# A change to a kernel

A Trainium2 kernel in raw Bass. Each change is traced through the code before it is run; then its result is given, and at the end why.

## The inputs

The reference program's inputs, by name, type and shape:

~~~text
x: float32 [16, 128, 256]
ctx_1024: float32 [16, 128, 256]
L0_attn_Wq: float32 [256, 1024]
L0_attn_Wk: float32 [256, 1024]
L0_attn_Wv: float32 [256, 1024]
L0_attn_Wg: float32 [256, 1024]
L0_attn_Wo: float32 [1024, 256]
L0_xattn_W: float32 [256, 256]
L0_ffn_gate_w: float32 [8, 256]
L0_ffn_down_w: float32 [8, 64, 256]
L0_ffn_down_b: float32 [8, 64]
L0_ffn_up_w: float32 [8, 256, 64]
L0_ffn_up_b: float32 [8, 256]
~~~

## The kernel

This version passes the check below. Parts that the changes do not touch are left out, as marked.

~~~python
from contextlib import ExitStack
import numpy as np
import concourse.bass as bass
from concourse import mybir
P = 128
F32 = mybir.dt.float32
F32R = mybir.dt.float32r
I32 = mybir.dt.int32
U32 = mybir.dt.uint32
ALU = mybir.AluOpType
ACT = mybir.ActivationFunctionType
AX = mybir.AxisListType.X
LN_EPS = 1e-5
NORM_EPS = 1e-12
TOPW_EPS = 1e-8
LEVELS = 7
BLOCK = 32
OUTER = LEVELS - 1
INNER = 5
def shape_constants(sequences):
    ident = np.eye(P, dtype=np.float32)
    s = np.arange(P)[:, None] % BLOCK
# ... lines 23 to 25 left out
    owned = np.stack([np.tile(m, (1, sequences)) for m in owned], axis=1).astype(np.float32)
    experts = np.broadcast_to(np.arange(8, dtype=np.float32), (P, 8)).copy()
    return ident, owned, experts
def decoder_kernel(nc, x, ctx, ctxT, wq, wk, wv, wg, wo, xwT, gateT, downT, down_b, up, up_b,
                   ident_c, owned_c, experts_c, out):
    B, T, D = x.shape
    H = wq.shape[1] // P
    KC = D // P
    GB = 4
    NG = B // GB
    N = GB * T
    E = gateT.shape[1]
    EJ = downT.shape[1] // P
    assert T == P and D == 256 and N == 512 and E == 8
    with ExitStack() as stack:
        def sb(name, shape, dt=F32):
            return stack.enter_context(nc.sbuf_tensor(name, shape, dt))
        def bank(name):
            return stack.enter_context(nc.psum_tensor(name, [P, 512], F32))
        def sem(name):
            return stack.enter_context(nc.semaphore(name))
        HI, LO = 0, 1
# ... lines 48 to 56 left out
        ident = sb("ident", [P, P])
        N_IN = GB * BLOCK
# ... lines 59 to 74 left out
        alpha = sb("alpha", [P, 2, N])
# ... lines 76 to 89 left out
        x_mid = sb("x_mid", [P, GB, D])
        xnT2 = sb("xnT2", [P, KC, N])
# ... lines 92 to 94 left out
        probs = sb("probs", [P, GB, T])
        prob_sum = sb("prob_sum", [P, GB])
        prob_rsum = sb("prob_rsum", [P, GB])
        probsT = sb("probsT", [P, GB, T])
# ... lines 99 to 110 left out
        weight_col = sb("weight_col", [P, EJ, GB])
        weightT = sb("weightT", [E, GB, T])
        hidden = sb("hidden", [P, EJ, N])
# ... lines 114 to 129 left out
        tail_mm = (sem("tail_mm0"), sem("tail_mm1"))
        tail_free = (sem("tail_free0"), sem("tail_free1"))
# ... lines 132 to 137 left out
        ln_stat, ln_var, ln_out = sem("ln_stat"), sem("ln_var"), sem("ln_out")
        ln_rstd, rnorm_set, x_res_set = sem("ln_rstd"), sem("rnorm_set"), sem("x_res_set")
        row_stat, max_set, pooled_set, gate_max_set, logits_set, small, weighted = (
            sem(n) for n in ("row_stat", "max_set", "pooled_set", "gate_max_set", "logits_set", "small", "weighted"))
        (XT0, XT1, WO0, WO1, X2T0, X2T1, SCORES, PT, AV0, AV1, X3T0, X3T1,
         GATE, H0, H1, H2, H3, WT, UP0, UP1, KEY0, KEY1) = range(22)
        def fills(i, f):
            if isinstance(i, int) and i == 0:
                return 0 if f <= XT1 else 1
            return 11 * i - 9 + f // 2 - (1 if isinstance(i, int) and i == NG else 0)
        def norms_done(i, k):
            if isinstance(i, int) and i == 0:
                return 0
            return 3 * i - 2 + k - (1 if isinstance(i, int) and i == NG else 0)
        def positive(engine, s, value):
            if not isinstance(value, int) or value > 0:
                engine.wait_ge(s, value)
        def view(tensor, start, dims):
            whole = tensor[:]
            return bass.AP(whole.tensor, whole.offset + start, [list(whole.ap[0])] + dims)
        N_W, N_C = 16 * 7, 16 * 3
        block = stack.enter_context(nc.Block())
        @block.sync
        def _(sp):
# ... lines 162 to 170 left out
            for dst, src in ((ident, ident_c), (owned, owned_c), (experts, experts_c)):
                sp.dma_start(dst[:], src).then_inc(c_in, 16)
            for dst, src, s in ((stage_g, wg, wg_in), (stage_q, wq, wq_in), (stage_k, wk, wk_in), (stage_v, wv, wv_in)):
                sp.dma_start(dst.rearrange("p (c n) -> p c n", c=KC), src.rearrange("(c p) n -> p c n", p=P)).then_inc(s, 16)
# ... lines 175 to 189 left out
            def body(i, last):
                sp.wait_ge(tail_mm[1], fills(i, XT1))
                load_ctxT(i)
                if not last:
                    sp.wait_ge(x_res_set, i + 1)
                    sp.wait_ge(ln_out, norms_done(i, 0) + 1)
                    load_x(i + 1)
                sp.wait_ge(tail_mm[1], fills(i, AV1) + 1)
                load_ctx(i)
                store(i)
# ... lines 200 to 205 left out
        def _(pool):
# ... lines 207 to 211 left out
            def ln_power(i, k):
                pool.wait_ge(ln_var, norms_done(i, k) + 1)
                positive(pool, ln_out, norms_done(i, k))
                nc.gpsimd.tensor_tensor(rstd[:], var_eps[:], neg_half[:, 0:GB], ALU.pow).then_inc(ln_rstd, 1)
# ... lines 216 to 222 left out
            def reciprocal_norms(n, par):
# ... lines 224 to 227 left out
                nc.gpsimd.tensor_tensor(rnorm[:, par].rearrange("p a b -> p (a b)"),
                                        norm_sq[:].rearrange("p a b -> p (a b)"), neg_half[:],
                                        ALU.pow).then_inc(rnorm_set, 1)
            def q_decayed(n, par):
                pool.wait_ge(q_set, n + 1)
                pool.wait_ge(alpha_set, n + 1)
                if not (isinstance(n, int) and n < 2):
                    pool.wait_ge(level_mm, LEVELS * (n - 1))
                nc.gpsimd.tensor_tensor(qk_dec[:, par, 0], q_raw[:, par], alpha[:, par], ALU.mult).then_inc(level0_set, 1)
            def v_scaled(i, h):
                n, par = i * H + h, h % 2
                pool.wait_ge(v_raw_set, i * H + h // 2 * 2 + 2)
                pool.wait_ge(rnorm_set, n + 1)
                if not (isinstance(n, int) and n < 2):
                    pool.wait_ge(o_mm, n - 1)
                nc.gpsimd.tensor_tensor(v_sb[:, par], v_raw[:, h // 2 % 2, :, par],
                                        rnorm[:, par, 1].unsqueeze(2).broadcast_to([P, GB, P]),
                                        ALU.mult).then_inc(v_set, 1)
            def body(i, tail):
                ln_power(i, 0)
                q_decayed(i * H, 0)
                reciprocal_norms(i * H, 0)
                v_scaled(i, 0)
                keep_x(i)
                for h in range(H):
                    if tail and h == 0:
                        ln_power(i, 1)
                    if tail and h == 3:
                        ln_power(i, 2)
                    if h < H - 1:
                        q_decayed(i * H + h + 1, (h + 1) % 2)
                        reciprocal_norms(i * H + h + 1, (h + 1) % 2)
                        v_scaled(i, h + 1)
            body(0, False)
            with pool.Fori(1, NG) as i:
                body(i, True)
            ln_power(NG, 1)
            ln_power(NG, 2)
        @block.scalar
        def _(act):
            def head_in(n, par):
                act.wait_ge(g_mm, n + 1)
                if not (isinstance(n, int) and n < 2):
                    act.wait_ge(level_mm, LEVELS * (n - 1))
                nc.scalar.activation(alpha[:, par], bank_gv[:], ACT.Sigmoid).then_inc(alpha_set, 1)
                act.wait_ge(q_mm, n + 1)
                nc.scalar.copy(q_raw[:, par], bank_q[:]).then_inc(q_set, 1)
                act.wait_ge(k_mm, n + 1)
                nc.scalar.copy(qk_dec[:, par, 1], bank_k[:]).then_inc(k_set, 1)
            def v_out(i, m):
                pair, half = m // 2, m % 2
                act.wait_ge(v_mm, i * H + m + 1)
                positive(act, v_set, i * H + 2 * pair - 2)
                nc.scalar.copy(v_raw[:, pair % 2, 2 * half:2 * half + 2],
                               bank_gv[:].rearrange("p (b h v) -> p b h v", b=2, h=2)).then_inc(v_raw_set, 1)
            def oT_out(n, h):
                act.wait_ge(oT_mm, n + 1)
                nc.scalar.copy(oT_sb[:, h], bank_o[:]).then_inc(oT_set, 1)
            def expand(n):
                positive(act, o_mm, n)
                act.wait_ge(level_mm, LEVELS * (n + 1))
                near = bank_q[:, 0:GB * BLOCK].rearrange("p (b t) -> p b t", b=GB)
                far = bank_q[:, GB * BLOCK:3 * GB * BLOCK].rearrange("p (b t) -> p b t", b=GB)
# ... lines 291 to 297 left out
                last.then_inc(attnT_set, 1)
            def tail_to(dst, i, f):
                act.wait_ge(tail_mm[f % 2], fills(i, f) + 1)
                nc.scalar.copy(dst, tails[f % 2][:]).then_inc(tail_free[f % 2], 1)
            def gelu(i, f):
                j = f - H0
                act.wait_ge(tail_mm[f % 2], fills(i, f) + 1)
                nc.scalar.activation(hidden[:, j], tails[f % 2][:], ACT.Gelu,
                                     bias=downb_sb[:, j:j + 1]).then_inc(tail_free[f % 2], 1)
            def tail_first(i, s):
                if s == 1:
                    tail_to(xnT2[:, 0], i, X2T0)
                    tail_to(xnT2[:, 1], i, X2T1)
                if s == 2:
                    tail_to(probsT[:].rearrange("p b t -> p (b t)"), i, PT)
                if s == 4:
                    tail_to(xnT2[:, 0], i, X3T0)
                    tail_to(xnT2[:, 1], i, X3T1)
                if s == 6:
                    gelu(i, H3)
            def tail_middle(i, s):
                if s == 1:
                    act.wait_ge(max_set, i)
                    for b in range(GB):
                        last = nc.scalar.activation(probs[:, b], tail0[:, T * b:T * b + T], ACT.Exp,
                                                    bias=neg_max[:, b:b + 1], accum_out=prob_sum[:, b:b + 1])
                    last.then_inc(tail_free[0], 1)
                if s == 5:
                    act.wait_ge(logits_set, i)
                    nc.scalar.activation(gate_exp[:], logits[:], ACT.Exp).then_inc(gate_exp_set, 1)
                    gelu(i, H0)
            def tail_last(i, s):
                if s == 5:
                    gelu(i, H1)
                    gelu(i, H2)
            def split_weights(k):
                act.wait_ge((wg_in, wq_in, wk_in, wv_in)[k], 16)
                parts, whole = staged[k]
                nc.scalar.copy(parts[:, HI].rearrange("p c n -> p (c n)"), whole).then_inc(w_hi, 1)
            def body(i, tail, first=False):
                if first:
                    split_weights(0)
                for c in range(KC):
                    act.wait_ge(tail_mm[c], fills(i, XT0 + c) + 1)
                    nc.scalar.copy(xnT[:, HI, c], tails[c][:]).then_inc(xT_hi, 1)
                if first:
                    for k in range(1, 4):
                        split_weights(k)
                head_in(i * H, 0)
                v_out(i, 0)
                v_out(i, 1)
                if tail:
                    oT_out(i * H - 1, H - 1)
                for h in range(H):
                    n = i * H + h
                    if tail:
                        tail_first(i, h)
                    if h < H - 1:
                        head_in(n + 1, (h + 1) % 2)
                    if tail:
                        tail_middle(i, h)
                    if h + 2 < H:
                        v_out(i, h + 2)
                    expand(n)
                    if h > 0:
                        oT_out(n - 1, h - 1)
                    if tail:
                        tail_last(i, h)
                for c in range(KC):
                    tail_to(projT[:, c].rearrange("p b t -> p (b t)"), i, KEY0 + c)
            act.wait_ge(consts_set, 1)
# ... lines 369 to 371 left out
                body(i, True)
            oT_out(NG * H - 1, H - 1)
            for s in range(H):
                tail_first(NG, s)
                tail_middle(NG, s)
                tail_last(NG, s)
        @block.vector
        def _(dve):
            def wait_first(s, value):
                dve.wait_ge(s, value)
                nc.vector.memset(scratch[:], 0.0)
            def ln_stats(i, k, src):
                for b in range(GB):
                    last = nc.vector.bn_stats(stats[:, b], src[:, b])
                last.then_inc(ln_stat, 1)
            def ln_variance(i, k):
                base = norms_done(i, k)
                wait_first(ln_stat, 2 * base + 1)
                for b in range(GB):
                    last = nc.vector.bn_aggr(mean_var[:, b], stats[:, b])
                last.then_inc(ln_stat, 1)
                dve.wait_ge(ln_stat, 2 * base + 2)
                nc.vector.tensor_scalar(var_eps[:], mean_var[:, :, 1], LN_EPS, None, ALU.add).then_inc(ln_var, 1)
            def ln_normalize(i, k, src):
                dve.wait_ge(ln_rstd, norms_done(i, k) + 1)
                if k > 0:
                    f = (None, XT1, X2T1)[k]
                    if not (isinstance(i, int) and i == NG and k == 1):
                        dve.wait_ge(tail_mm[1], fills(i, f) + 1)
                for b in range(GB):
                    last = nc.vector.tensor_scalar(xn[:, b], src[:, b], mean_var[:, b, 0:1], rstd[:, b:b + 1],
                                                   ALU.subtract, ALU.mult)
                last.then_inc(ln_out, 1)
# ... lines 405 to 419 left out
            def mask(n, half):
                slots = slice(0, 4) if half == 0 else slice(4, 6)
                of_bank = (bank_lo, bank_hi)[half][:, 0:(4 if half == 0 else 2) * N_IN]
                dve.wait_ge(level_mm, LEVELS * n + (3 if half == 0 else 5))
                nc.vector.tensor_tensor(by_level[:, slots].rearrange("p l b t -> p l (b t)"),
                                        of_bank.rearrange("p (l m) -> p l m", m=N_IN),
                                        owned[:, slots], ALU.mult).then_inc(masked, 1)
                if half == 1:
                    dve.wait_ge(masked, 2 * n + 2)
                    positive(dve, attnT_set, n)
                    nc.vector.tensor_reduce(blocks[:].rearrange("p b t -> p (b t)"),
                                            by_level[:].rearrange("p l b t -> p (b t) l"), AX,
                                            ALU.add).then_inc(blocks_set, 1)
            def squares_in(n):
                dve.wait_ge(norm_mm, n + 1)
                positive(dve, rnorm_set, n)
                nc.vector.tensor_tensor(self_diag[:].rearrange("p (a b) t -> p a (b t)", a=2),
                                        bank_k[:, 0:2 * N_IN].rearrange("p (a m) -> p a m", a=2),
                                        owned[:, 0:1].broadcast_to([P, 2, N_IN]), ALU.mult).then_inc(self_set, 1)
                dve.wait_ge(self_set, 2 * n + 1)
                nc.vector.tensor_reduce(self_sq[:], self_diag[:], AX, ALU.add).then_inc(self_set, 1)
                dve.wait_ge(self_set, 2 * n + 2)
                nc.vector.tensor_scalar(norm_sq[:].rearrange("p a b -> p (a b)"), self_sq[:],
                                        NORM_EPS * NORM_EPS, None, ALU.max).then_inc(norm_sq_set, 1)
            def o_scaled(n, par):
                dve.wait_ge(o_mm, n + 1)
                positive(dve, oT_mm, n)
                nc.vector.tensor_tensor(o_sb[:], bank_o[:].rearrange("p (b v) -> p b v", b=GB),
                                        rnorm[:, par, 0].unsqueeze(2).broadcast_to([P, GB, P]),
                                        ALU.mult).then_inc(o_set, 1)
            SMALL = 11
            def softmaxed_gate(i, part):
                count = [SMALL * (i - 1) + (0, 5, 9)[part]]
                def link(ins, plain=False):
                    ins.then_inc(small, 1)
                    count[0] = count[0] + 1
                    (wait_first if plain else dve.wait_ge)(small, count[0])
                def wide(a):
                    return a.unsqueeze(2).broadcast_to([P, GB, E])
# ... lines 459 to 494 left out
            def cross_residual(i, f):
                dve.wait_ge(tail_mm[f % 2], fills(i, f) + 1)
                for m in range(2):
                    b = 2 * (f - AV0) + m
                    ins = nc.vector.scalar_tensor_tensor(
                        out=x_mid[:, b], in0=tails[f % 2][:, D * m:D * m + D], scalar=prob_rsum[:, b:b + 1],
                        in1=x_mid[:, b], op0=ALU.mult, op1=ALU.add)
                ins.then_inc(tail_free[f % 2], 1)
            def last_residual(i, f):
                dve.wait_ge(out_free, 16 * i)
                k = f - UP0
                dve.wait_ge(tail_mm[k], fills(i, f) + 1)
                nc.vector.tensor_tensor(out_sb[:, 2 * k:2 * k + 2],
                                        tails[k][:].rearrange("p (b d) -> p b d", b=2),
                                        x_mid[:, 2 * k:2 * k + 2], ALU.add).then_inc(tail_free[k], 1)
            def weigh(i, j):
                dve.wait_ge(tail_free[(H0 + j) % 2], fills(i, H0 + j) + 1)
                hj = hidden[:, j].rearrange("p (b t) -> p b t", b=GB)
                nc.vector.tensor_tensor(hj, hj, weight_col[:, j].unsqueeze(2).broadcast_to([P, GB, T]),
                                        ALU.mult).then_inc(weighted, 1)
            def tail_part(i, s, slot):
                at = (s, slot)
                if at == (0, 2):
                    for f in (WO0, WO1):
                        dve.wait_ge(tail_free[f % 2], fills(i, f) + 1)
                    ln_stats(i, 1, x_mid)
                if at == (0, 3):
                    ln_variance(i, 1)
                if at == (0, 5):
                    ln_normalize(i, 1, x_mid)
                if at == (1, 5):
                    dve.wait_ge(tail_mm[0], fills(i, SCORES) + 1)
                    nc.vector.tensor_reduce(row_max[:], tail0[:].rearrange("p (b t) -> p b t", b=GB), AX,
                                            ALU.max).then_inc(row_stat, 1)
                    dve.wait_ge(row_stat, 2 * (i - 1) + 1)
                    nc.vector.tensor_scalar(neg_max[:], row_max[:], -1.0, None, ALU.mult).then_inc(max_set, 1)
                if at == (2, 2):
                    dve.wait_ge(tail_free[0], fills(i, SCORES) + 1)
                    nc.vector.reciprocal(prob_rsum[:], prob_sum[:]).then_inc(row_stat, 1)
                if at == (2, 5):
                    dve.wait_ge(row_stat, 2 * (i - 1) + 2)
                    cross_residual(i, AV0)
                if at == (2, 6):
                    cross_residual(i, AV1)
                if at == (3, 1):
                    for f in (AV0, AV1):
                        dve.wait_ge(tail_free[f % 2], fills(i, f) + 1)
                    ln_stats(i, 2, x_mid)
                if at == (3, 2):
                    ln_variance(i, 2)
                if at == (3, 4):
                    ln_normalize(i, 2, x_mid)
                if s == 4 and slot in (2, 3):
                    c = slot - 2
                    dve.wait_ge(tail_free[c], fills(i, X3T0 + c) + 1)
                    nc.vector.tensor_reduce(pooled[:, GB * c:GB * c + GB],
                                            xnT2[:, c].rearrange("p (b t) -> p b t", b=GB), AX,
                                            ALU.add).then_inc(pooled_set, 1)
                if at == (5, 1):
                    dve.wait_ge(tail_mm[0], fills(i, GATE) + 1)
                    nc.vector.tensor_scalar(logits[:].rearrange("p b e -> p (b e)"), tail0[:, 0:GB * E], 1.0 / T, None,
                                            ALU.mult).then_inc(tail_free[0], 1)
                    dve.wait_ge(tail_free[0], fills(i, GATE) + 1)
                    nc.vector.tensor_reduce(gate_max[:], logits[:], AX, ALU.max).then_inc(gate_max_set, 1)
                    dve.wait_ge(gate_max_set, i)
                    nc.vector.tensor_tensor(logits[:], logits[:], gate_max[:].unsqueeze(2).broadcast_to([P, GB, E]),
                                            ALU.subtract).then_inc(logits_set, 1)
                if s == 5 and slot in (4, 5, 6):
                    softmaxed_gate(i, slot - 4)
                if s == 6 and slot in (1, 2, 3, 4):
                    weigh(i, slot - 1)
                if at == (7, 0):
                    dve.wait_ge(tail_mm[1], fills(i, WT) + 1)
                    nc.vector.tensor_copy(weightT[:].rearrange("e b t -> e (b t)"), tail1[0:E, :]).then_inc(tail_free[1], 1)
                if at == (7, 3):
                    last_residual(i, UP0)
                if at == (7, 5):
                    last_residual(i, UP1)
            def split_weights(k):
                dve.wait_ge(w_hi, k + 1)
                parts, whole = staged[k]
                upper = parts[:, HI].bitcast(F32).rearrange("p c n -> p (c n)")
                nc.vector.tensor_tensor(parts[:, LO].rearrange("p c n -> p (c n)"), whole, upper,
                                        ALU.subtract).then_inc(w_split, 1)
            def body(i, tail, first=False):
                dve.wait_ge(x_in, 16 * (i + 1))
                ln_stats(i, 0, x_next)
                ln_variance(i, 0)
                ln_normalize(i, 0, x_next)
                for c in range(KC):
                    dve.wait_ge(xT_hi, KC * i + c + 1)
                    nc.vector.tensor_tensor(xnT[:, LO, c], tails[c][:], xnT[:, HI, c].bitcast(F32),
                                            ALU.subtract).then_inc(tail_free[c], 1)
                if first:
                    for k in range(4):
                        split_weights(k)
                if tail:
                    o_scaled(i * H - 1, (H - 1) % 2)
                squares_in(i * H)
                if tail:
                    residual(i)
                for h in range(H):
                    n, par, more = i * H + h, h % 2, h < H - 1
                    if tail:
                        tail_part(i, h, 0)
                    for l in range(1, LEVELS):
                        decay(n, par, l)
                        if l == 3:
                            mask(n, 0)
                        if l == 4 and h > 0:
                            o_scaled(n - 1, 1 - par)
                        if l == 5 and more:
                            squares_in(n + 1)
                        if l == 6:
                            mask(n, 1)
                        if tail:
                            tail_part(i, h, l)
            dve.wait_ge(c_in, N_C)
            body(0, False, first=True)
# ... lines 614 to 621 left out
        def _(pe):
            mm = nc.tensor.matmul
            PARTS = ((HI, HI), (HI, LO), (LO, HI))
# ... lines 625 to 630 left out
            def project_g(i, h):
                n = i * H + h
                positive(pe, v_raw_set, n + (1 if h > 0 else 0))
                project(wg_sb, bank_gv, h).then_inc(g_mm, 1)
            def project_q(n, h):
                positive(pe, attnT_set, n - (1 if h > 0 else 0))
                project(wq_sb, bank_q, h).then_inc(q_mm, 1)
            def project_k(n, h):
                positive(pe, norm_sq_set, n)
                project(wk_sb, bank_k, h).then_inc(k_mm, 1)
            def project_v(i, m):
                pair, half = m // 2, m % 2
                if m != 1:
                    pe.wait_ge(alpha_set, i * H + max(m, 1))
                else:
                    pe.wait_ge(v_raw_set, i * H + 1)
                for k in range(2):
                    b = 2 * half + k
                    for c in range(KC):
                        for part, (a, w) in enumerate(PARTS):
                            last = mm(bank_gv[:, 2 * P * k:2 * P * k + 2 * P], xnT[:, a, c, T * b:T * b + T],
                                      wv_sb[:, w, c, 2 * P * pair:2 * P * pair + 2 * P],
                                      start=(c == 0 and part == 0), stop=(c == KC - 1 and part == 2))
                last.then_inc(v_mm, 1)
            def norms(n, par):
                pe.wait_ge(q_set, n + 1)
                pe.wait_ge(k_set, n + 1)
                block_products(bank_k, 0, q_raw[:, par], q_raw[:, par])
                block_products(bank_k, 1, qk_dec[:, par, 1], qk_dec[:, par, 1]).then_inc(norm_mm, 1)
# ... lines 660 to 692 left out
            def attend(n, par):
                positive(pe, oT_set, n)
                pe.wait_ge(attnT_set, n + 1)
                pe.wait_ge(v_set, n + 1)
                for b in range(GB):
                    last = mm(bank_o[:, P * b:P * b + P], attnT[:, b], v_sb[:, par, b], start=True, stop=True)
                last.then_inc(o_mm, 1)
            def attend_transposed(n):
                pe.wait_ge(o_set, n + 1)
                for b in range(GB):
                    last = nc.tensor.transpose(bank_o[:, P * b:P * b + P], o_sb[:, b], ident[:])
                last.then_inc(oT_mm, 1)
            def fill(i, f):
                positive(pe, tail_free[f % 2], fills(i, f))
                return tails[f % 2]
            def transposed(i, f0):
                for c in range(KC):
                    dst = fill(i, f0 + c)
                    for b in range(GB):
                        last = nc.tensor.transpose(dst[:, T * b:T * b + T], xn[:, b, P * c:P * c + P], ident[:])
                    last.then_inc(tail_mm[(f0 + c) % 2], 1)
# ... lines 714 to 722 left out
            def output_projection(i):
                pe.wait_ge(oT_set, H * i)
                for f in (WO0, WO1):
                    dst = fill(i, f)
                    for m in range(2):
                        b = 2 * (f - WO0) + m
                        for h in range(H):
                            last = mm(dst[:, D * m:D * m + D], oT_sb[:, h, T * b:T * b + T], wo_sb[:, h],
                                      start=(h == 0), stop=(h == H - 1))
                    last.then_inc(tail_mm[f % 2], 1)
            def up_projection(i, b):
                k, m = b // 2, b % 2
                dst = tails[k]
                if m == 0:
                    pe.wait_ge(weighted, EJ * i)
                    pe.wait_ge(tail_free[1], fills(i, WT) + 1)
                    fill(i, UP0 + k)
                for j in range(EJ):
                    mm(dst[:, D * m:D * m + D], hidden[:, j, T * b:T * b + T], up_sb[:, j],
                       start=(j == 0), stop=False)
                last = mm(dst[:, D * m:D * m + D], weightT[:, b], upb_sb[:], start=False, stop=True)
                if m == 1:
                    last.then_inc(tail_mm[k], 1)
            def tail_middle(i, s):
                if s == 1:
                    pe.wait_ge(tail_free[0], fills(i, X2T0) + 1)
                    pe.wait_ge(tail_free[1], fills(i, X2T1) + 1)
                    dst = fill(i, SCORES)
                    for b in range(GB):
                        for c in range(KC):
                            last = mm(dst[:, T * b:T * b + T], xnT2[:, c, T * b:T * b + T], projT[:, c, b],
                                      start=(c == 0), stop=(c == KC - 1))
                    last.then_inc(tail_mm[0], 1)
                if s == 2:
                    pe.wait_ge(tail_free[1], fills(i, PT) + 1)
                    pe.wait_ge(ctx_in, 16 * i)
                    for f in (AV0, AV1):
                        dst = fill(i, f)
                        for m in range(2):
                            b = 2 * (f - AV0) + m
                            last = mm(dst[:, D * m:D * m + D], probsT[:, b], ctx_sb[:, b], start=True, stop=True)
                        last.then_inc(tail_mm[f % 2], 1)
            def tail_last(i, s):
                if s == 0 or s == 3:
                    pe.wait_ge(ln_out, norms_done(i, 1 if s == 0 else 2) + 1)
                    transposed(i, X2T0 if s == 0 else X3T0)
                if s == 1:
                    pe.wait_ge(tail_free[0], fills(i, SCORES) + 1)
                    dst = fill(i, PT)
                    for b in range(GB):
                        last = nc.tensor.transpose(dst[:, T * b:T * b + T], probs[:, b], ident[:])
                    last.then_inc(tail_mm[1], 1)
                if s == 4:
                    pe.wait_ge(pooled_set, KC * i)
                    dst = fill(i, GATE)
                    for b in range(GB):
                        for c in range(KC):
                            last = mm(dst[:, E * b:E * b + E],
                                      pooled[:, GB * c + b:GB * c + b + 1].broadcast_to([P, P]), gate_sb[:, c],
                                      start=(c == 0), stop=(c == KC - 1))
                    last.then_inc(tail_mm[0], 1)
                if s == 4 or s == 5:
                    for f in (H0,) if s == 4 else (H1, H2, H3):
                        j = f - H0
                        dst = fill(i, f)
                        for c in range(KC):
                            last = mm(dst[:], down_sb[:, c, P * j:P * j + P], xnT2[:, c], start=(c == 0),
                                      stop=(c == KC - 1))
                        last.then_inc(tail_mm[f % 2], 1)
                if s == 6:
                    pe.wait_ge(small, 11 * i)
                    dst = fill(i, WT)
                    for b in range(GB):
                        last = nc.tensor.transpose(dst[0:E, T * b:T * b + T], weight[:, b], ident[:])
                    last.then_inc(tail_mm[1], 1)
            def body(i, tail, first=False):
                n = i * H
                pe.wait_ge(ln_out, norms_done(i, 0) + 1)
                transposed(i, XT0)
                if tail:
                    attend(n - 1, (H - 1) % 2)
                pe.wait_ge(tail_free[1], fills(i, XT1) + 1)
                pe.wait_ge(tail_free[0], fills(i, XT0) + 1)
                if first:
                    pe.wait_ge(w_split, 1)
# ... lines 808 to 823 left out
                for h in range(H):
                    n, par, more = i * H + h, h % 2, h < H - 1
                    up = tail and not more
                    level(n, par, 0, more)
                    if more:
                        project_g(i, h + 1)
                    if up:
                        up_projection(i, 0)
                    level(n, par, 1, more)
                    if more:
                        project_q(n + 1, h + 1)
                    if up:
                        up_projection(i, 1)
                    level(n, par, 2, more)
                    if more:
                        project_k(n + 1, h + 1)
                    if up:
                        up_projection(i, 2)
                    level(n, par, 3, more)
                    if h > 0:
                        attend(n - 1, 1 - par)
                    if tail:
                        tail_middle(i, h)
                    level(n, par, 4, more)
                    if more:
                        norms(n + 1, 1 - par)
                    if up:
                        up_projection(i, 3)
                    level(n, par, 5, more)
                    if h + 2 < H:
                        project_v(i, h + 2)
                    level(n, par, 6, more)
                    if h > 0:
                        attend_transposed(n - 1)
                    if tail:
                        tail_last(i, h)
                if first:
                    pe.wait_ge(w_in, N_W)
                cross_keys(i)
# ... lines 863 to 868 left out
            attend_transposed(NG * H - 1)
            output_projection(NG)
            for s in range(H):
                tail_middle(NG, s)
                tail_last(NG, s)
            for b in range(GB):
                up_projection(NG, b)
def kernel(x, ctx_1024, L0_attn_Wq, L0_attn_Wk, L0_attn_Wv, L0_attn_Wg, L0_attn_Wo, L0_xattn_W,
# ... lines 877 to 879 left out
    E, BN, D = L0_ffn_down_w.shape
    ident, owned, experts = shape_constants(4)
# ... lines 882 to 896 left out
    args = [nc.dram_tensor(name, a.shape, mybir.dt.from_np(a.dtype), kind="ExternalInput").ap()
            for name, a in arrays.items()]
    out = nc.dram_tensor("out_dram", x.shape, F32, kind="ExternalOutput").ap()
# ... lines 900 to 903 left out
~~~

## The check

Each version is built for the chip and then run in the instruction-level simulator with its race detector on. The run must end, and the outputs must be finite and agree with the reference within bounds. A version can fail by a data race, a semaphore race, a deadlock, NaN or inf, wrong values, a read of memory that it has not written, or a refusal by the build. The simulator fills memory that was never written with NaN and refuses most reads of bytes that still belong to an earlier tile.

## Change 1, to the kernel above

~~~diff
--- before.py
+++ after.py
@@ -155,6 +155,7 @@
         def view(tensor, start, dims):
             whole = tensor[:]
             return bass.AP(whole.tensor, whole.offset + start, [list(whole.ap[0])] + dims)
+        SMALL = 11
         N_W, N_C = 16 * 7, 16 * 3
         block = stack.enter_context(nc.Block())
         @block.sync
@@ -243,6 +244,12 @@
                 nc.gpsimd.tensor_tensor(v_sb[:, par], v_raw[:, h // 2 % 2, :, par],
                                         rnorm[:, par, 1].unsqueeze(2).broadcast_to([P, GB, P]),
                                         ALU.mult).then_inc(v_set, 1)
+            def weigh(i, j):
+                pool.wait_ge(tail_free[(H0 + j) % 2], fills(i, H0 + j) + 1)
+                pool.wait_ge(small, SMALL * i)
+                hj = hidden[:, j].rearrange("p (b t) -> p b t", b=GB)
+                nc.gpsimd.tensor_tensor(hj, hj, weight_col[:, j].unsqueeze(2).broadcast_to([P, GB, T]),
+                                        ALU.mult).then_inc(weighted, 1)
             def body(i, tail):
                 ln_power(i, 0)
                 q_decayed(i * H, 0)
@@ -250,30 +257,40 @@
                 v_scaled(i, 0)
                 keep_x(i)
                 for h in range(H):
+                    if h < H - 1:
+                        q_decayed(i * H + h + 1, (h + 1) % 2)
                     if tail and h == 0:
                         ln_power(i, 1)
                     if tail and h == 3:
                         ln_power(i, 2)
                     if h < H - 1:
-                        q_decayed(i * H + h + 1, (h + 1) % 2)
                         reciprocal_norms(i * H + h + 1, (h + 1) % 2)
                         v_scaled(i, h + 1)
+                    if tail and h == 6:
+                        for j in range(EJ):
+                            weigh(i, j)
             body(0, False)
             with pool.Fori(1, NG) as i:
                 body(i, True)
             ln_power(NG, 1)
             ln_power(NG, 2)
+            for j in range(EJ):
+                weigh(NG, j)
         @block.scalar
         def _(act):
-            def head_in(n, par):
+            def head_in(n, par, hook):
+                hook("first")
                 act.wait_ge(g_mm, n + 1)
                 if not (isinstance(n, int) and n < 2):
                     act.wait_ge(level_mm, LEVELS * (n - 1))
                 nc.scalar.activation(alpha[:, par], bank_gv[:], ACT.Sigmoid).then_inc(alpha_set, 1)
+                hook("alpha")
                 act.wait_ge(q_mm, n + 1)
                 nc.scalar.copy(q_raw[:, par], bank_q[:]).then_inc(q_set, 1)
+                hook("q")
                 act.wait_ge(k_mm, n + 1)
                 nc.scalar.copy(qk_dec[:, par, 1], bank_k[:]).then_inc(k_set, 1)
+                hook("k")
             def v_out(i, m):
                 pair, half = m // 2, m % 2
                 act.wait_ge(v_mm, i * H + m + 1)
@@ -304,32 +321,31 @@
                 act.wait_ge(tail_mm[f % 2], fills(i, f) + 1)
                 nc.scalar.activation(hidden[:, j], tails[f % 2][:], ACT.Gelu,
                                      bias=downb_sb[:, j:j + 1]).then_inc(tail_free[f % 2], 1)
-            def tail_first(i, s):
-                if s == 1:
+            def tail_part(i, s, place):
+                at = (s, place)
+                if at == (1, "alpha"):
                     tail_to(xnT2[:, 0], i, X2T0)
                     tail_to(xnT2[:, 1], i, X2T1)
-                if s == 2:
-                    tail_to(probsT[:].rearrange("p b t -> p (b t)"), i, PT)
-                if s == 4:
-                    tail_to(xnT2[:, 0], i, X3T0)
-                    tail_to(xnT2[:, 1], i, X3T1)
-                if s == 6:
-                    gelu(i, H3)
-            def tail_middle(i, s):
-                if s == 1:
+                if at == (2, "first"):
                     act.wait_ge(max_set, i)
                     for b in range(GB):
                         last = nc.scalar.activation(probs[:, b], tail0[:, T * b:T * b + T], ACT.Exp,
                                                     bias=neg_max[:, b:b + 1], accum_out=prob_sum[:, b:b + 1])
                     last.then_inc(tail_free[0], 1)
-                if s == 5:
+                if at == (2, "q"):
+                    tail_to(probsT[:].rearrange("p b t -> p (b t)"), i, PT)
+                if at == (4, "alpha"):
+                    tail_to(xnT2[:, 0], i, X3T0)
+                    tail_to(xnT2[:, 1], i, X3T1)
+                if at == (5, "k"):
                     act.wait_ge(logits_set, i)
                     nc.scalar.activation(gate_exp[:], logits[:], ACT.Exp).then_inc(gate_exp_set, 1)
                     gelu(i, H0)
-            def tail_last(i, s):
-                if s == 5:
+                if at == (5, "last"):
                     gelu(i, H1)
                     gelu(i, H2)
+                if at == (6, "first"):
+                    gelu(i, H3)
             def split_weights(k):
                 act.wait_ge((wg_in, wq_in, wk_in, wv_in)[k], 16)
                 parts, whole = staged[k]
@@ -343,26 +359,24 @@
                 if first:
                     for k in range(1, 4):
                         split_weights(k)
-                head_in(i * H, 0)
+                head_in(i * H, 0, lambda place: None)
                 v_out(i, 0)
                 v_out(i, 1)
                 if tail:
                     oT_out(i * H - 1, H - 1)
                 for h in range(H):
                     n = i * H + h
-                    if tail:
-                        tail_first(i, h)
+                    def hook(place):
+                        if tail:
+                            tail_part(i, h, place)
                     if h < H - 1:
-                        head_in(n + 1, (h + 1) % 2)
-                    if tail:
-                        tail_middle(i, h)
+                        head_in(n + 1, (h + 1) % 2, hook)
                     if h + 2 < H:
                         v_out(i, h + 2)
                     expand(n)
                     if h > 0:
                         oT_out(n - 1, h - 1)
-                    if tail:
-                        tail_last(i, h)
+                    hook("last")
                 for c in range(KC):
                     tail_to(projT[:, c].rearrange("p b t -> p (b t)"), i, KEY0 + c)
             act.wait_ge(consts_set, 1)
@@ -372,18 +386,18 @@
                 body(i, True)
             oT_out(NG * H - 1, H - 1)
             for s in range(H):
-                tail_first(NG, s)
-                tail_middle(NG, s)
-                tail_last(NG, s)
+                for place in ("first", "alpha", "q", "k", "last"):
+                    tail_part(NG, s, place)
         @block.vector
         def _(dve):
             def wait_first(s, value):
                 dve.wait_ge(s, value)
                 nc.vector.memset(scratch[:], 0.0)
-            def ln_stats(i, k, src):
-                for b in range(GB):
+            def ln_stats(i, k, src, half=None):
+                for b in range(GB) if half is None else (2 * half, 2 * half + 1):
                     last = nc.vector.bn_stats(stats[:, b], src[:, b])
-                last.then_inc(ln_stat, 1)
+                if half != 0:
+                    last.then_inc(ln_stat, 1)
             def ln_variance(i, k):
                 base = norms_done(i, k)
                 wait_first(ln_stat, 2 * base + 1)
@@ -447,7 +461,6 @@
                 nc.vector.tensor_tensor(o_sb[:], bank_o[:].rearrange("p (b v) -> p b v", b=GB),
                                         rnorm[:, par, 0].unsqueeze(2).broadcast_to([P, GB, P]),
                                         ALU.mult).then_inc(o_set, 1)
-            SMALL = 11
             def softmaxed_gate(i, part):
                 count = [SMALL * (i - 1) + (0, 5, 9)[part]]
                 def link(ins, plain=False):
@@ -507,50 +520,47 @@
                 nc.vector.tensor_tensor(out_sb[:, 2 * k:2 * k + 2],
                                         tails[k][:].rearrange("p (b d) -> p b d", b=2),
                                         x_mid[:, 2 * k:2 * k + 2], ALU.add).then_inc(tail_free[k], 1)
-            def weigh(i, j):
-                dve.wait_ge(tail_free[(H0 + j) % 2], fills(i, H0 + j) + 1)
-                hj = hidden[:, j].rearrange("p (b t) -> p b t", b=GB)
-                nc.vector.tensor_tensor(hj, hj, weight_col[:, j].unsqueeze(2).broadcast_to([P, GB, T]),
-                                        ALU.mult).then_inc(weighted, 1)
             def tail_part(i, s, slot):
                 at = (s, slot)
-                if at == (0, 2):
+                if at == (0, 1):
                     for f in (WO0, WO1):
                         dve.wait_ge(tail_free[f % 2], fills(i, f) + 1)
-                    ln_stats(i, 1, x_mid)
+                if s == 0 and slot in (1, 2):
+                    ln_stats(i, 1, x_mid, slot - 1)
                 if at == (0, 3):
                     ln_variance(i, 1)
-                if at == (0, 5):
+                if at == (0, 6):
                     ln_normalize(i, 1, x_mid)
-                if at == (1, 5):
+                if at == (1, 6):
                     dve.wait_ge(tail_mm[0], fills(i, SCORES) + 1)
                     nc.vector.tensor_reduce(row_max[:], tail0[:].rearrange("p (b t) -> p b t", b=GB), AX,
                                             ALU.max).then_inc(row_stat, 1)
                     dve.wait_ge(row_stat, 2 * (i - 1) + 1)
                     nc.vector.tensor_scalar(neg_max[:], row_max[:], -1.0, None, ALU.mult).then_inc(max_set, 1)
-                if at == (2, 2):
+                if at == (2, 3):
                     dve.wait_ge(tail_free[0], fills(i, SCORES) + 1)
                     nc.vector.reciprocal(prob_rsum[:], prob_sum[:]).then_inc(row_stat, 1)
-                if at == (2, 5):
+                if at == (2, 6):
                     dve.wait_ge(row_stat, 2 * (i - 1) + 2)
                     cross_residual(i, AV0)
-                if at == (2, 6):
+                if at == (3, 0):
                     cross_residual(i, AV1)
                 if at == (3, 1):
                     for f in (AV0, AV1):
                         dve.wait_ge(tail_free[f % 2], fills(i, f) + 1)
-                    ln_stats(i, 2, x_mid)
-                if at == (3, 2):
+                if s == 3 and slot in (1, 2):
+                    ln_stats(i, 2, x_mid, slot - 1)
+                if at == (3, 3):
                     ln_variance(i, 2)
-                if at == (3, 4):
+                if at == (3, 6):
                     ln_normalize(i, 2, x_mid)
-                if s == 4 and slot in (2, 3):
-                    c = slot - 2
+                if s == 4 and slot in (3, 6):
+                    c = slot // 6
                     dve.wait_ge(tail_free[c], fills(i, X3T0 + c) + 1)
                     nc.vector.tensor_reduce(pooled[:, GB * c:GB * c + GB],
                                             xnT2[:, c].rearrange("p (b t) -> p b t", b=GB), AX,
                                             ALU.add).then_inc(pooled_set, 1)
-                if at == (5, 1):
+                if at == (5, 2):
                     dve.wait_ge(tail_mm[0], fills(i, GATE) + 1)
                     nc.vector.tensor_scalar(logits[:].rearrange("p b e -> p (b e)"), tail0[:, 0:GB * E], 1.0 / T, None,
                                             ALU.mult).then_inc(tail_free[0], 1)
@@ -559,16 +569,16 @@
                     dve.wait_ge(gate_max_set, i)
                     nc.vector.tensor_tensor(logits[:], logits[:], gate_max[:].unsqueeze(2).broadcast_to([P, GB, E]),
                                             ALU.subtract).then_inc(logits_set, 1)
-                if s == 5 and slot in (4, 5, 6):
-                    softmaxed_gate(i, slot - 4)
-                if s == 6 and slot in (1, 2, 3, 4):
-                    weigh(i, slot - 1)
+                if at == (5, 6):
+                    softmaxed_gate(i, 0)
+                if s == 6 and slot in (1, 2):
+                    softmaxed_gate(i, slot)
                 if at == (7, 0):
                     dve.wait_ge(tail_mm[1], fills(i, WT) + 1)
                     nc.vector.tensor_copy(weightT[:].rearrange("e b t -> e (b t)"), tail1[0:E, :]).then_inc(tail_free[1], 1)
                 if at == (7, 3):
                     last_residual(i, UP0)
-                if at == (7, 5):
+                if at == (7, 6):
                     last_residual(i, UP1)
             def split_weights(k):
                 dve.wait_ge(w_hi, k + 1)
@@ -601,12 +611,12 @@
                         decay(n, par, l)
                         if l == 3:
                             mask(n, 0)
-                        if l == 4 and h > 0:
+                        if l == 5 and h > 0:
                             o_scaled(n - 1, 1 - par)
-                        if l == 5 and more:
-                            squares_in(n + 1)
                         if l == 6:
                             mask(n, 1)
+                        if l == 6 and more:
+                            squares_in(n + 1)
                         if tail:
                             tail_part(i, h, l)
             dve.wait_ge(c_in, N_C)
@@ -743,8 +753,12 @@
                 last = mm(dst[:, D * m:D * m + D], weightT[:, b], upb_sb[:], start=False, stop=True)
                 if m == 1:
                     last.then_inc(tail_mm[k], 1)
-            def tail_middle(i, s):
-                if s == 1:
+            def tail_part(i, s, l):
+                at = (s, l)
+                if at == (1, 1) or at == (4, 1):
+                    pe.wait_ge(ln_out, norms_done(i, 1 if s == 1 else 2) + 1)
+                    transposed(i, X2T0 if s == 1 else X3T0)
+                if at == (1, 3):
                     pe.wait_ge(tail_free[0], fills(i, X2T0) + 1)
                     pe.wait_ge(tail_free[1], fills(i, X2T1) + 1)
                     dst = fill(i, SCORES)
@@ -753,7 +767,13 @@
                             last = mm(dst[:, T * b:T * b + T], xnT2[:, c, T * b:T * b + T], projT[:, c, b],
                                       start=(c == 0), stop=(c == KC - 1))
                     last.then_inc(tail_mm[0], 1)
-                if s == 2:
+                if at == (2, 2):
+                    pe.wait_ge(tail_free[0], fills(i, SCORES) + 1)
+                    dst = fill(i, PT)
+                    for b in range(GB):
+                        last = nc.tensor.transpose(dst[:, T * b:T * b + T], probs[:, b], ident[:])
+                    last.then_inc(tail_mm[1], 1)
+                if at == (2, 4):
                     pe.wait_ge(tail_free[1], fills(i, PT) + 1)
                     pe.wait_ge(ctx_in, 16 * i)
                     for f in (AV0, AV1):
@@ -762,17 +782,7 @@
                             b = 2 * (f - AV0) + m
                             last = mm(dst[:, D * m:D * m + D], probsT[:, b], ctx_sb[:, b], start=True, stop=True)
                         last.then_inc(tail_mm[f % 2], 1)
-            def tail_last(i, s):
-                if s == 0 or s == 3:
-                    pe.wait_ge(ln_out, norms_done(i, 1 if s == 0 else 2) + 1)
-                    transposed(i, X2T0 if s == 0 else X3T0)
-                if s == 1:
-                    pe.wait_ge(tail_free[0], fills(i, SCORES) + 1)
-                    dst = fill(i, PT)
-                    for b in range(GB):
-                        last = nc.tensor.transpose(dst[:, T * b:T * b + T], probs[:, b], ident[:])
-                    last.then_inc(tail_mm[1], 1)
-                if s == 4:
+                if at == (5, 1):
                     pe.wait_ge(pooled_set, KC * i)
                     dst = fill(i, GATE)
                     for b in range(GB):
@@ -781,16 +791,16 @@
                                       pooled[:, GB * c + b:GB * c + b + 1].broadcast_to([P, P]), gate_sb[:, c],
                                       start=(c == 0), stop=(c == KC - 1))
                     last.then_inc(tail_mm[0], 1)
-                if s == 4 or s == 5:
-                    for f in (H0,) if s == 4 else (H1, H2, H3):
+                if at == (5, 1) or at == (5, 6):
+                    for f in (H0,) if l == 1 else (H1, H2, H3):
                         j = f - H0
                         dst = fill(i, f)
                         for c in range(KC):
                             last = mm(dst[:], down_sb[:, c, P * j:P * j + P], xnT2[:, c], start=(c == 0),
                                       stop=(c == KC - 1))
                         last.then_inc(tail_mm[f % 2], 1)
-                if s == 6:
-                    pe.wait_ge(small, 11 * i)
+                if at == (6, 6):
+                    pe.wait_ge(small, SMALL * i)
                     dst = fill(i, WT)
                     for b in range(GB):
                         last = nc.tensor.transpose(dst[0:E, T * b:T * b + T], weight[:, b], ident[:])
@@ -824,39 +834,26 @@
                 for h in range(H):
                     n, par, more = i * H + h, h % 2, h < H - 1
                     up = tail and not more
-                    level(n, par, 0, more)
-                    if more:
-                        project_g(i, h + 1)
-                    if up:
-                        up_projection(i, 0)
-                    level(n, par, 1, more)
-                    if more:
-                        project_q(n + 1, h + 1)
-                    if up:
-                        up_projection(i, 1)
-                    level(n, par, 2, more)
-                    if more:
-                        project_k(n + 1, h + 1)
-                    if up:
-                        up_projection(i, 2)
-                    level(n, par, 3, more)
-                    if h > 0:
-                        attend(n - 1, 1 - par)
-                    if tail:
-                        tail_middle(i, h)
-                    level(n, par, 4, more)
-                    if more:
-                        norms(n + 1, 1 - par)
-                    if up:
-                        up_projection(i, 3)
-                    level(n, par, 5, more)
-                    if h + 2 < H:
-                        project_v(i, h + 2)
-                    level(n, par, 6, more)
-                    if h > 0:
-                        attend_transposed(n - 1)
-                    if tail:
-                        tail_last(i, h)
+                    for l in range(LEVELS):
+                        level(n, par, l, more)
+                        if tail:
+                            tail_part(i, h, l)
+                        if l == 0 and more:
+                            project_g(i, h + 1)
+                        if l == 1 and more:
+                            project_q(n + 1, h + 1)
+                        if l == 2 and more:
+                            project_k(n + 1, h + 1)
+                        if l == 3 and h > 0:
+                            attend(n - 1, 1 - par)
+                        if l == 4 and more:
+                            norms(n + 1, 1 - par)
+                        if l == 5 and h + 2 < H:
+                            project_v(i, h + 2)
+                        if l == 6 and h > 0:
+                            attend_transposed(n - 1)
+                        if up and l in (0, 1, 2, 4):
+                            up_projection(i, min(l, 3))
                 if first:
                     pe.wait_ge(w_in, N_W)
                 cross_keys(i)
@@ -869,8 +866,8 @@
             attend_transposed(NG * H - 1)
             output_projection(NG)
             for s in range(H):
-                tail_middle(NG, s)
-                tail_last(NG, s)
+                for l in range(LEVELS):
+                    tail_part(NG, s, l)
             for b in range(GB):
                 up_projection(NG, b)
 def kernel(x, ctx_1024, L0_attn_Wq, L0_attn_Wk, L0_attn_Wv, L0_attn_Wg, L0_attn_Wo, L0_xattn_W,
~~~

### Trace

1. The hunks in order.
 - Shared scope: `SMALL = 11` moves up.
 - Pool: `weigh` arrives (hidden, weight_col, tail_free, small, weighted). `q_decayed` goes ahead of `ln_power`, and weigh runs at h == 6 and after the loop.
 - Scalar: `head_in` gains hooks; `tail_first/middle/last` become `tail_part` at places first, alpha, q, k, last (xnT2, probs, probsT, gate_exp, hidden).
 - Vector: `ln_stats` in halves; weigh removed; slots of LN, row max, reciprocal, cross_residual, pooled, logits, softmaxed_gate, last_residual shifted; `o_scaled` l=4 to 5; `squares_in` l=5 to 6, after mask.
 - PE: `tail_part(i, s, l)` replaces tail_middle/tail_last and is called right after `level` and before the projections, attend and attend_transposed. The epilogue loops over l.

2. weigh on Pool. Operands hidden and weight_col are SBUF tensors, so Pool may access them. Is hidden written before it is read? `pool.wait_ge(tail_free[(H0 + j) % 2], fills(i, H0 + j) + 1)` follows the gelu increment on the same bank: H0=13 uses bank 1, H1 bank 0, H2 bank 1, H3 bank 0. Who orders weight_col? `pool.wait_ge(small, SMALL * i)` waits for all 11 links of softmaxed_gate, whose body is partly left out. The next DVE write of weight_col follows `tail_mm` of UP0, which follows PE's `weighted` wait, so reuse is ordered. The removed DVE copy takes only its tail_free waits with it.

3. Pool order at h=0 and h=3. Can q_decayed block ln_power in a cycle? q_decayed(n+1) needs q_set and alpha_set from ACT's head_in, fed by PE project_g and project_q after levels 0 and 1. DVE waits on ln_rstd only at (0,6) and (3,6), after decay 6 and squares_in. PE reaches the projections without that normalize. No cycle there.

4. ln_stats halves. Half 0 has no increment; half 1 increments ln_stat once, so the count stays 2 per norm. VectorE's queue is strict FIFO, and bn_aggr waits for the increment on the last bn_stats. At (3,1) both AV tail_free waits precede half 0. The x_mid reads are covered.

5. pooled: `c = slot // 6` gives 3//6 = 0 and 6//6 = 1, both right. o_scaled(n-1) at l=5 still precedes squares_in(n+1) at l=6 on DVE, so the rnorm slot of the same parity is read before norm_sq_set lets it be rewritten. The body of reciprocal_norms is partly left out.

6. Head 1 and 2 of the tail, i=1. PE at (1,1) fills X2T0 and X2T1 before project_q; ACT copies them at "alpha", before its q_mm wait. PE at (1,3) waits on those copies and writes SCORES. DVE reads it at (1,6), and ACT's exp at (2,"first") waits max_set. PE at (2,2) waits tail_free[0] for that exp, writes PT before project_k, and ACT copies PT at (2,"q") before waiting k_mm. (2,4) then finds PT freed. This chain moves.

7. Head 4 and 5. X3T is written at (4,1) and copied at (4,"alpha"). pooled is finished at (4,6), and PE at (5,1) writes GATE (bank 0) and H0 (bank 1). DVE at (5,2) frees GATE and sets logits; ACT at (5,"k") does gate_exp and `gelu(i, H0)`. k_set was already incremented, so PE's norms are not held.

8. PE at (5,6): `for f in (H0,) if l == 1 else (H1, H2, H3)`, each with `fill`, which waits `tail_free[f % 2] >= fills(i, f)`. With i=1, fills is 2 + f//2.
 - H1 = 14, bank 0: tail_free[0] >= 9, met by GATE's DVE read (fills(GATE) = 8, plus 1).
 - H2 = 15, bank 1: tail_free[1] >= 9, met by gelu(H0) (fills 8, plus 1).
 - H3 = 16, bank 0: tail_free[0] >= 10, which needs the increment of gelu(H1), fills(H1) + 1 = 10.

9. Where does ACT issue gelu(H1)? Only at `if at == (5, "last")`. In ACT's body for h=5 the order is head_in, v_out(7), `expand(n)`, `oT_out(n - 1, h - 1)`, `hook("last")`. With i=1 and H=8 (tail parts reach s=7; H itself is wq.shape[1]//P), n = 13 and oT_out(12) waits `oT_mm >= 13`.

10. Who makes oT_mm 13? `attend_transposed(n - 1)` with n = 13, on PE at h=5. The new loop reads `level(n, par, l, more)`, then `tail_part(i, h, l)`, and only later `if l == 6 and h > 0: attend_transposed(n - 1)`. So at l=6 PE must finish (5,6), H3's fill included, before it can issue attend_transposed(12). Previously attend_transposed preceded tail_last, so ACT could pass oT_out and issue the gelus while PE stood at H3.

11. Can anything else break it? Earlier increments of oT_mm total 12: attend_transposed for n=0..11, the last at h=4. tail_free[0] is incremented only by readers of bank 0 tiles; every one before gelu(H1) is already counted up to 9. The PE queue cannot pass its own wait: the Trainium skill's TensorE page states that matmuls keep program order and only LDWEIGHTS is pulled ahead. The ScalarE queue is strict FIFO, so gelu(H1) cannot pass oT_out. Thus PE waits for gelu(H1), ACT waits for oT_mm, and oT_mm waits for PE.

12. Does it hold in general? The three waits depend on i only through offsets, so the first trip of `Fori(1, NG)` meets it. The epilogue with i = NG has no oT_out between tail parts and would not close the cycle, but it comes after. body(0) has tail False and passes.

13. Remaining places, briefly. (6,6) would wait small 11*i, produced by DVE (6,2), without a cycle. up_projection at l = 0, 1, 2, 4 maps to b = 0, 1, 2, 3; weighted is set by Pool after small. DVE's (7,0) copy of WT needs PE (6,6), issued in the previous head. None of these faults, and none is reached.

14. Weighing: no race was found before the stall in the printed lines, and the cycle of steps 8 to 11 is met on every schedule in the first tail trip at head 5. The forecast is a hang.

Verdict before the run: it deadlocks (chance of passing: 3 in 100).

### Result

The version deadlocked.

~~~text
DeadlockException: Deadlock detected!
simulate(): machine quiescent with 22 timeline(s) still parked — deadlock:
  Core 0: PE waits for ACT, ACT waits for PE.
  The program has branches, so an instruction said to be still to come may never run.
  Core 0: PE is stuck at I-5545 (Matmult, kernel.py:799): tail_free0 (Sem124) is 9 and must be >= 10. ACT I-703 (TensorCopy, kernel.py:318) adds 1 on each pass of its loop, and ACT is stuck in that loop at I-853; 19 more instructions would add to it.
  Core 0: ACT is stuck at I-853 (TensorCopy, kernel.py:302): oT_mm (Sem121) is 12 and must be >= 13. PE I-4075 (Matmult, kernel.py:713) adds 1 on each pass of its loop, and PE is stuck
~~~

## Trying a fix

Steps 8 to 11 found it: PE's `tail_free0` 9 against 10 is the H3 fill; ACT's `oT_mm` 12 against 13 is `oT_out`. The message's PE producer is cut. A repair must issue `attend_transposed` before `tail_part` at l = 6, the old order.

~~~diff
--- before.py
+++ after.py
@@ -837,4 +837,6 @@
                     for l in range(LEVELS):
                         level(n, par, l, more)
+                        if l == 6 and h > 0:
+                            attend_transposed(n - 1)
                         if tail:
                             tail_part(i, h, l)
@@ -851,6 +853,4 @@
                         if l == 5 and h + 2 < H:
                             project_v(i, h + 2)
-                        if l == 6 and h > 0:
-                            attend_transposed(n - 1)
                         if up and l in (0, 1, 2, 4):
                             up_projection(i, min(l, 3))
~~~

The transpose needs only `o_set`, which DVE's `o_scaled` raises at l = 5 from the `attend` at l = 3, so `oT_mm` reaches 13 before PE meets H3. ACT then passes `oT_out` and runs `gelu(i, H1)`. No count changes. At (6, 6) the same order is harmless. The remaining risk is a second fault in head 6 or 7, or in the left-out DVE epilogue; the printed waits show none. Chance of passing: 87 in 100.

The patched version passed the check.

The run confirms that the new order ends the deadlock and that the check finds no second fault in head 6, head 7 or the epilogue; the patched version was not run on a chip. The patch cures the cycle and keeps the merged `tail_part`. At (5, 6) and (6, 6) PE now meets the wait for `o_set` before the fills of the tail. The "must" of the try is too strict: moving `hook("last")` ahead of `oT_out` on ACT was another place (not run). Nor is the PE producer cut from the message: it names I-4075 (Matmult, kernel.py:713), and only the rest of that sentence is missing.

## Why change 1 failed

The rule is that of step 11: two in-order engines must not each place the signal that the other waits for behind the wait for the other's signal. It comes from the code and from the Trainium skill's pages on TensorE and PSUM, by which matmuls keep program order and ScalarE's queue is strict FIFO. Before the change the separate calls, with the transpose ahead of `tail_last(i, h)`, protected these waits. A chip would hang as well (not run).

The trace in hindsight. The forecast of the trace was right, and steps 8 to 11 decided it; step 10 found the moved order that matters. Step 3 says that DVE waits on `ln_rstd` "only at (0,6) and (3,6)"; `ln_normalize(i, 0, x_next)` at the head of `body` waits on it too, which does not alter the verdict. Step 2 rested partly on the left-out body of `softmaxed_gate` and step 5 on that of `reciprocal_norms`. The result settles the doubt over H, since its counts fit H = 8 and i = 1. The patched version leaves the Pool `weigh`, the LN halves and the slot moves as they are, so the check accepts them together.

To carry over. When separate calls in one engine's program are merged into a common slot, check the order inside the slot: a signal that another in-order engine needs before it can raise a semaphore to some count, as when it frees a buffer, must be issued ahead of the wait for that count.
